# A change to a kernel

A Trainium2 kernel in raw Bass. Each change is traced through the code before it is run; then its result is given, and at the end why.

## The reference

~~~python
import numpy as np
import jax
import jax.numpy as jnp
def _softmax(x, axis=-1):
    return jax.nn.softmax(x, axis=axis)
def _gelu(x):
    return jax.nn.gelu(x, approximate=True)
def _silu(x):
    return jax.nn.silu(x)
def _sigmoid(x):
    return jax.nn.sigmoid(x)
def _layernorm(x, axis=-1, eps=1e-05):
    m = jnp.mean(x, axis=axis, keepdims=True)
    v = jnp.var(x, axis=axis, keepdims=True)
    return (x - m) / jnp.sqrt(v + eps)
def _scatter_add(tgt, idx, src, axis=0):
    return tgt.at[idx].add(src)
def _segment_sum(src, seg, n):
    return jax.ops.segment_sum(src, seg, n)
kernel_name = 'mk_adj_preln_d1_adj_r2_48ab88'
def setup_inputs(seed: int=0):
    np.random.seed(seed)
    _w = jnp.asarray
    def _rec_inputs():
        import jax
        import jax.numpy as jnp
        _gk = jax.random.key(seed)
        x = -0.0005207 + 1.001 * jax.random.normal(jax.random.fold_in(_gk, 1), (8192, 128), jnp.float32)
        _w = (1.0 + jnp.arange(8192, dtype=jnp.float32)) ** (-0.5)
        _w = _w / _w.mean()
        _pij = jnp.clip(0.00195312 * _w[:, None] * _w[None, :], 0.0, 1.0)
        _a = jax.random.uniform(jax.random.fold_in(_gk, 2), (8192, 8192)) < _pij
        adj = _a.astype(jnp.int32)
        return (x, adj)
    x, adj = _rec_inputs()
    def _L0_gnn_setup():
        import jax, jax.numpy as jnp
        import numpy as np
        ALPHA = 0.2
        NEG_INF = -9000000000000000.0
        key = jax.random.key(seed)
        k1, k2, k3, k4 = jax.random.split(key, 4)
        N, F_in, F_out = (4096, 128, 128)
        x = jax.random.normal(k1, (N, F_in), dtype=jnp.float32)
        adj = jax.random.randint(k2, (N, N), 0, 2, dtype=jnp.int32)
        W = jax.random.normal(k3, (F_in, F_out), dtype=jnp.float32) * (1.0 / np.sqrt(F_in))
        a = jax.random.normal(k4, (2 * F_out, 1), dtype=jnp.float32) * 0.05
        return {'x': x, 'adj': adj, 'W': W, 'a': a}
    _L0_gnn_all = _L0_gnn_setup()
    _L0_gnn_in = {k: v for k, v in _L0_gnn_all.items() if k in ('W', 'a')}
    del _L0_gnn_all
    return {'x': x, 'adj': adj, 'L0_gnn_W': _L0_gnn_in['W'], 'L0_gnn_a': _L0_gnn_in['a']}
def reference(x, adj, L0_gnn_W, L0_gnn_a):
    import jax
    import jax.numpy as jnp
    def _L0_gnn_ref(x, adj, W, a):
        import jax, jax.numpy as jnp
        import numpy as np
        ALPHA = 0.2
        NEG_INF = -9000000000000000.0
        h = x @ W
        F_out = h.shape[1]
        a1 = a[:F_out, 0]
        a2 = a[F_out:, 0]
        s1 = h @ a1
        s2 = h @ a2
        e = jax.nn.leaky_relu(s1[:, None] + s2[None, :], negative_slope=ALPHA)
        scores = jnp.where(adj > 0, e, NEG_INF)
        attention = jax.nn.softmax(scores, axis=1)
        h_prime = attention @ h
        return jax.nn.elu(h_prime)
    h = jnp.maximum(_layernorm(x, axis=-1), 0.0)
    x = x + _L0_gnn_ref(h, adj, L0_gnn_W, L0_gnn_a)
    return x
_drawn_inputs = setup_inputs
def setup_inputs(seed=0):
    import zlib
    import numpy as np
    out = dict(_drawn_inputs(seed))
    spreads = {}
    factors = {}
    for name, (base, spread) in spreads.items():
        noise = np.random.default_rng([zlib.crc32(name.encode()), seed]).standard_normal(out[name].shape)
        drawn = base * np.exp(spread * noise) if base else spread * noise
        out[name] = jnp.asarray(drawn.astype(out[name].dtype))
    for name, factor in factors.items():
        out[name] = (out[name] * factor).astype(out[name].dtype)
    return out
~~~

## The kernel

This version passes the check below. Parts that the changes do not touch are left out, as marked.

~~~python
import concourse.bass as bass
from concourse import mybir
from contextlib import ExitStack
dt = mybir.dt
ALU = mybir.AluOpType
ACT = mybir.ActivationFunctionType
AX = mybir.AxisListType
ALPHA = 0.2
EPS = 1e-5
TWO, SIGN = 0x40, 0x80
EDGE = TWO | SIGN
TWO4, SIGN4 = TWO * 0x01010101, SIGN * 0x01010101
FP16_TOP = 32768.0
def build(nc, x, adj, W, a, out):
    N, F = x.shape
    P = 128
    NB = N // P
    NQ = 4
    QC = N // NQ
    NH = 2
    CC = QC // NH
    NS = 4
    NT = CC // 128
    NK = 4
    NJ = NH * NT * NK
    NI = NB // 2
    CH = 2 * NH
    R = F + 1
    UW = 2 * R + 6
    CW = CC // 4
    G = NJ // NK
    XP = 4
    GP = G // XP
# ... lines 34 to 39 left out
    with ctx:
        def sb(name, shape, d):
            return ctx.enter_context(nc.sbuf_tensor(name, shape, d))
        def bank(name):
            return ctx.enter_context(nc.psum_tensor(name, [P, 512], f32))
        def sem(name):
            return ctx.enter_context(nc.semaphore(name))
# ... lines 47 to 52 left out
        s2row = sb("s2row", [P, QC], f32)
# ... lines 54 to 58 left out
        h_bound = sb("h_bound", [P, 1], f32)
        mean_h = sb("mean_h", [P, F], f32)
# ... lines 61 to 66 left out
        ident = sb("ident", [P, P], f32)
        w_sb = sb("w_sb", [P, F], f32)
# ... lines 69 to 73 left out
        small = sb("small", [P, 20], f32)
        hn_t_high = sb("hn_t_high", [P, G // 2, NK * P], f32)
        bexp = sb("bexp", [P, 2, NJ], f32)
        bscaled = sb("bscaled", [P, 2, NJ], f32)
# ... lines 78 to 95 left out
        UVR = len(uv32)
        fallback, y, ymin, yexp, positive, xres, result = [
            hn[:, i // 2, 2 * (i % 2):2 * (i % 2) + 2, :] for i in range(7)]
        early = uv_flat[:, low_start - N:low_start].bitcast(f32)
        sel = early[:, 0:NQ * P].rearrange("p (g q a) -> p g q a", g=NQ, q=NQ)
        ln = early[:, NQ * P:NQ * P + 8 * NB].rearrange("p (i b) -> p i b", b=NB)
        stats = early[:, NQ * P + 8 * NB:NQ * P + 14 * NB].rearrange("p (b i) -> p b i", i=6)
        s_turned = early[:, NQ * P + 14 * NB:NQ * P + (14 + 8 * XP) * NB].rearrange("p (j a) -> p j a", a=32)
        s1_turned, s2_turned = s_turned[:, :, 0], s_turned[:, :, 16]
        later = NQ * P + (14 + 8 * XP) * NB
        w_t, w_sq, colmean_rep, ones = [early[:, later + P * i:later + P * (i + 1)] for i in range(4)]
        sums = uv_more[:, :, :, :].rearrange("p w k f -> p (w k f)")[:, 0:2 * R]\
            .rearrange("p (i c) -> p i c", c=R)
        edge_words = [edge[:, h, :].bitcast(u32) for h in range(NH)]
        code_words = [code[:, h, :].bitcast(u32) for h in range(NH)]
        acc_plus = [bank(f"acc_plus{i}") for i in range(2)]
        acc_minus = [bank(f"acc_minus{i}") for i in range(2)]
# ... lines 113 to 116 left out
        mean_ps = acc_minus[1][:, 0:F]
        max_ps = acc_minus[1][:, F:2 * F]
        s1b_ps = acc_minus[1][:, 512 - NS * NB:512]
        HB = 4
# ... lines 121 to 126 left out
        ident_ready = sem("ident_ready")
        ones_ready = sem("ones_ready")
        weights_step = sem("weights_step")
# ... lines 130 to 144 left out
        s2row_mm = sem("s2row_mm")
        s2_copied = sem("s2_copied")
# ... lines 147 to 150 left out
        s2max_ready = sem("s2max_ready")
        bexp_ready = sem("bexp_ready")
        aexp_ready = sem("aexp_ready")
        mean_step = sem("mean_step")
        mean_mm = sem("mean_mm")
        max_mm = sem("max_mm")
        rstd_ready = sem("rstd_ready")
        s_turned_parts = sem("s_turned_parts")
        bscaled_ready = sem("bscaled_ready")
        den_high = sem("den_high")
        den_low = sem("den_low")
        h_mm = sem("h_mm")
        uv32_ready = sem("uv32_ready")
        high_ready = sem("high_ready")
        low_pool = sem("low_pool")
        low_dve = sem("low_dve")
        edge_dve = sem("edge_dve")
        signs_ready = sem("signs_ready")
        s1_fetched = sem("s1_fetched")
        code_ready = sem("code_ready")
        code_turned = sem("code_turned")
# ... lines 172 to 176 left out
        sums_ready = sem("sums_ready")
        finish_step = sem("finish_step")
        elu_exp = sem("elu_exp")
        xres_landed = sem("xres_landed")
        result_ready = sem("result_ready")
        result_stored = sem("result_stored")
        FINISH_STEPS, HALF_STEPS = 9, 8
        POOL_GROUPS = (1, 3, 5, 7, 9, 11, 13, 15)
        DVE_EVACS = (4, 8, 9, 10, 11, 12, 13, 14, 15)
        LOW_DVE = (0, 14, 15)
        block = ctx.enter_context(nc.Block())
        def parity(n, q):
            return q % 2 if isinstance(n, int) and n == 0 else q // NH
        def half(n, q):
            return q // 2 if isinstance(n, int) and n == 0 else q % NH
        def load_first(eng, q):
            for s in range(NS):
                for g in range(NQ):
                    eng.dma_start(raw_slot[q][32 * g:32 * g + 32, s, :],
                                  adj_view[g, q % 2, s // 2, s % 2, 0, :, :, CC * (q // 2):CC * (q // 2 + 1)])\
                        .then_inc(adj_landed[q], 16)
        def load_rows(eng, n, q, landed):
            for s in range(2):
                for g in (0, 2, 1, 3):
                    eng.dma_start(raw_rows[q][32 * g:32 * g + 32, s, :],
                                  adj_view[g, q // 2, q % 2, s, n, :, :, :]).then_inc(landed, 16)
        def load_xres(eng, n):
            for s in range(NS):
                eng.dma_start(xres[32 * s:32 * s + 32, :, :], x_tiles[n, s // 2, s % 2, :, :, :, :])\
                    .then_inc(xres_landed, 16)
        def store_result(eng, n):
            for s in range(NS):
                eng.dma_start(out_tiles[n, s // 2, s % 2, :, :, :, :], result[32 * s:32 * s + 32, :, :])\
                    .then_inc(result_stored, 16)
        def store_half(eng, par, parts):
            for s in parts:
                eng.dma_start(out_tiles[NI - 1, s // 2, s % 2, :, :, par, :], result[32 * s:32 * s + 32, par, :])\
                    .then_inc(result_stored, 16)
        def load_x(eng, i, quarters, landed):
            for g in quarters:
                eng.dma_start(x_sb[:, i, g, :, :], x_quarters[g, :, i, :, :])\
                    .then_inc(landed, 16)
        def by_set(gr):
            return hn_t_parts[gr // GP].rearrange("f t (k n) -> f k t n", k=NK)[:, gr % GP, :, :]\
                .rearrange("f t (g b) -> f t g b", g=NQ)
        def by_node(bank_):
            return bank_[:, :].rearrange("f (g t b) -> f t g b", g=NQ, t=NK)
        def by_quarter(row, parts):
            return row.rearrange("p (g t) -> p g t", g=NQ)[:, :, NK * XP * parts[0]:NK * XP * (parts[-1] + 1)]
        def pool_groups(gr):
            return len([g for g in POOL_GROUPS if g <= gr])
        def wait_normalised(eng, gr):
            eng.wait_ge(hn_act, gr + 1 - pool_groups(gr))
            if pool_groups(gr):
                eng.wait_ge(hn_pool, pool_groups(gr))
        def evacs_dve(gr):
            return len([g for g in DVE_EVACS if g <= gr])
        def wait_evacuated(eng, gr):
            if evacs_dve(gr):
                eng.wait_ge(evac_dve, evacs_dve(gr))
            if gr + 1 > evacs_dve(gr):
                eng.wait_ge(evac_act, gr + 1 - evacs_dve(gr))
        def lows_dve(gr):
            return len([g for g in LOW_DVE if g <= gr])
        def lows_pool(gr):
            return 2 * (gr + 1) - lows_dve(gr)
        def den_columns(h, column):
            sets = slice(NJ // NH * h, NJ // NH * (h + 1))
            return uv[:, sets, :].rearrange("p j (w c) -> p j w c", c=UW)[:, :, :, column]
        def den_values(h):
            return bexp[:, :, NJ // NH * h:NJ // NH * (h + 1)].rearrange("p w j -> p j w")
        def low_part(eng, gr, w):
            lo = uv[:, NK * gr:NK * gr + NK, UW * w + R:UW * w + R + F]
            hi = uv[:, NK * gr:NK * gr + NK, UW * w:UW * w + F]
            return eng.tensor_tensor(lo, uv32[gr % UVR][w], hi, ALU.subtract)
        @block.sync
        def _(sp):
            for g in range(NQ):
                load_x(sp, 0, (g,), x_started[g])
            sp.dma_start(w_sb[:, :], W).then_inc(w_landed, 16)
            for i in range(2):
                sp.dma_start(a_sb[:, i:i + 1], a[i * F:(i + 1) * F, :]).then_inc(w_landed, 16)
            for g in range(NQ):
                load_x(sp, 1, (g,), x_followed[g])
            for i in range(2, XP):
                load_x(sp, i, range(NQ), x_landed[i])
            for q in range(CH):
                load_first(sp, q)
            for q in range(CH):
                sp.wait_ge(edge_dve, q + 1)
                load_rows(sp, 1, q, adj_landed[q])
            sp.wait_ge(low_pool, lows_pool(G - 1))
            sp.wait_ge(low_dve, lows_dve(G - 1))
            load_xres(sp, 0)
            with sp.Fori(2, NI) as n:
                sp.wait_ge(result_ready, n - 1)
                store_result(sp, n - 2)
                load_xres(sp, n - 1)
            sp.wait_ge(result_ready, NI - 1)
            store_result(sp, NI - 2)
            load_xres(sp, NI - 1)
            sp.wait_ge(result_ready, NI)
            store_half(sp, 0, range(NS))
            sp.wait_ge(result_ready, NI + 1)
            store_half(sp, 1, (0, 1))
            sp.wait_ge(result_stored, 16 * NS * (NI + 1))
        @block.gpsimd
        def _(pool):
            pool.memset(ident[:, :], 0.0).then_inc(ident_ready, 1)
            pool.wait_ge(ident_ready, 1)
            pool.affine_select(out=ident[:, :], in_=ident[:, :], compare_op=ALU.not_equal, fill=1.0,
                               base=0, pattern=[[-1, P]], channel_multiplier=1).then_inc(ident_ready, 1)
            pool.wait_ge(ident_ready, 2)
            for g in range(NQ):
                for q in range(NQ):
                    pool.tensor_copy(sel[:, g, q, :].rearrange("p (e l) -> p e l", l=4),
                                     ident[:, 32 * g:32 * g + 32].rearrange("p (l e) -> p e l", l=4))\
                        .then_inc(ident_ready, 1)
            for gr in POOL_GROUPS:
                pool.wait_ge(rstd_ready, gr // GP + 1)
                if gr >= 4:
                    pool.wait_ge(turned, gr - 3)
                for g in range(NQ):
                    b = NQ * gr + g
                    ins = pool.tensor_scalar(hn[:, gr % 4, g, :], x_sb[:, gr // GP, g, gr % GP, :], ln[:, 7, b:b + 1],
                                             ln[:, 3, b:b + 1], ALU.mult, ALU.add)
                ins.then_inc(hn_pool, 1)
            def refill(n, q):
                pool.wait_ge(edge_dve, CH * n + q - CH + 1)
                load_rows(pool, n, q, adj_landed_pool[q])
            def den_lows(h):
                pool.wait_ge(den_high, h + 1)
                pool.tensor_tensor(den_columns(h, R + F), den_values(h), den_columns(h, F), ALU.subtract)\
                    .then_inc(den_low, 1)
            for gr in range(G):
                if gr % NT == 0:
                    den_lows(gr // NT)
                for w in range(1 if gr in LOW_DVE else 2):
                    pool.wait_ge(high_ready, 2 * gr + w + 1)
                    low_part(pool, gr, w).then_inc(low_pool, 1)
            with pool.Fori(2, NI) as n:
                for q in range(CH):
                    refill(n, q)
        @block.scalar
        def _(act):
            def signs(n, q, groups):
                c = CH * n + q
                h, slot = half(n, q), q % 2
                looped = not isinstance(n, int)
                if groups[0] == 0 and (looped or c >= 2):
                    act.wait_ge(code_turned, c - 1)
                    if looped and q % NH == 0:
                        act.wait_ge(s1_fetched, 2 * n - 3 + parity(n, q))
                for s in groups:
                    bias = s1_now[:, parity(n, q), s:s + 1] if looped else s1bias_at(n, q, s)
                    act.activation(code[:, slot, s * CC:(s + 1) * CC], s2row[:, h * CC:(h + 1) * CC],
                                   ACT.Sign, bias=bias).then_inc(signs_ready, 1)
            def fetch_s1(n, par):
                act.activation(s1_now[:, par:par + 1, :], s1bias[:, bass.ds(2 * n + par, 1), :], ACT.Copy)\
                    .then_inc(s1_fetched, 1)
            def chunk(n, q):
                signs(n, q, range(NS))
            def s1bias_at(n, q, s):
                b = 2 * n + parity(n, q)
                return s1bias[:, bass.ds(b, 1), s:s + 1].rearrange("p b s -> p (b s)")
            def scale_plus(pair, par):
                first = isinstance(pair, int) and pair == 0
                act.wait_ge(chunk_summed, CH * pair + (3 + par if first else NH * par + NH))
                act.wait_ge(pair_factors, pair + 1)
                act.activation(scaled_plus[:, par, :], acc_plus[par][:, 0:2 * R], ACT.Copy,
                               scale=a_now[:, par:par + 1]).then_inc(plus_scaled, 1)
            def fetch_factors(pair):
                act.activation(a_now[:, :], a_plus[:, bass.ds(2 * pair, 2)], ACT.Copy)\
                    .then_inc(pair_factors, 1)
            def elu_exponential(pair):
                act.wait_ge(finish_step, FINISH_STEPS * pair + 8)
                act.activation(yexp[:, :, :], ymin[:, :, :], ACT.Exp).then_inc(elu_exp, 1)
            def last_exponential(par):
                act.wait_ge(finish_step, FINISH_STEPS * (NI - 1) + HALF_STEPS * par + 7)
                act.activation(yexp[:, par, :], ymin[:, par, :], ACT.Exp).then_inc(elu_exp, 1)
            def root(i):
                part = slice(i * NB // XP, (i + 1) * NB // XP)
                act.wait_ge(var_ready, i + 1)
                act.activation(ln[:, 2, part], ln[:, 1, part], ACT.Sqrt).then_inc(root_ready, 1)
            def normalise(gr):
                act.wait_ge(rstd_ready, gr // GP + 1)
                if gr >= 4:
                    act.wait_ge(turned, gr - 3)
                for g in range(NQ):
                    b = NQ * gr + g
                    ins = act.activation(hn[:, gr % 4, g, :], x_sb[:, gr // GP, g, gr % GP, :], ACT.Identity,
                                         scale=ln[:, 7, b:b + 1], bias=ln[:, 3, b:b + 1])
                ins.then_inc(hn_act, 1)
            def evacuate(gr):
                act.wait_ge(turned, gr + 1)
                act.activation(by_set(gr), by_node(work[gr % 4]), ACT.Relu,
                               accum_out=colsum[:, gr:gr + 1]).then_inc(evac_act, 1)
            def s2_rows(i):
                act.wait_ge(s2row_mm, i + 1)
                act.activation(s2row[:, 512 * i:512 * (i + 1)].rearrange("p (m b k) -> p m b k", k=NK, b=32),
                               s2row_ps[:, :].rearrange("p (m k b) -> p m b k", k=NK, b=32),
                               ACT.Copy).then_inc(s2_copied, 1)
            def spread_wa():
                act.wait_ge(pe_weights, 3)
                act.activation(wa_rep[:, 0:32].rearrange("p (i o) -> p i o", i=2),
                               misc_ps[:, 128:130].rearrange("p (i o) -> p i o", o=1).to_broadcast([P, 2, 16]),
                               ACT.Copy).then_inc(wa_ready, 1)
                act.activation(wa_rep[:, 32:64], misc_ps[:, 129:130].to_broadcast([P, 32]), ACT.Copy)\
                    .then_inc(wa_ready, 1)
# ... lines 386 to 402 left out
            root(3)
            act.wait_ge(weights_step, 3)
            act.activation(small[:, 3:4], small[:, 2:3], ACT.Sqrt, scale=float(F)).then_inc(bound_root, 1)
            normalise(10)
            normalise(12)
            normalise(14)
            act.wait_ge(minus_one, 1)
            act.activation(small[:, 11:12], small[:, 7:8], ACT.Exp)
            s2_rows(1)
            act.wait_ge(s1bias_ready, 1)
            act.wait_ge(s2_copied, 2)
            signs(0, 0, (0, 1, 2, 3))
            def den_highs(h):
                act.wait_ge(bexp_ready, 3)
                act.activation(den_columns(h, F), den_values(h), ACT.Copy).then_inc(den_high, 1)
            def s1_columns():
                act.wait_ge(s1bias_ready, 2)
                for s in range(NS):
                    rows = slice(32 * s, 32 * s + 32)
                    ins = act.activation(s1col[rows, :], s1bias[rows, :, s], ACT.Copy)
                ins.then_inc(s1col_ready, 1)
            def row_factors():
                act.wait_ge(s1col_ready, 1)
                for i in range(2):
                    act.activation(zmax[:, i, :], s1col[:, :], ACT.Relu, scale=(2 * i - 1) * (1.0 - ALPHA),
                                   bias=small[:, 18 + i:19 + i]).then_inc(zmax_ready, 1)
                act.wait_ge(zmax_ready, 2)
                act.activation(a_plus[:, :], zmax[:, 0, :], ACT.Exp, scale=-1.0).then_inc(aexp_ready, 1)
                act.activation(a_minus[:, :], zmax[:, 1, :], ACT.Exp, scale=-1.0).then_inc(aexp_ready, 1)
            def high_parts(gr):
                for w in range(2):
                    act.wait_ge(uv32_ready, 2 * gr + w + 1)
                    act.activation(uv[:, NK * gr:NK * gr + NK, UW * w:UW * w + F],
                                   uv32[gr % UVR][w], ACT.Copy).then_inc(high_ready, 1)
            act.wait_ge(s_turned_parts, XP)
            act.wait_ge(s2_step, 2)
            act.activation(bexp[:, 0, :], s2_turned, ACT.Exp, bias=small[:, 16:17]).then_inc(bexp_ready, 1)
            act.activation(bexp[:, 1, :], s2_turned, ACT.Exp, bias=small[:, 17:18],
                           scale=ALPHA).then_inc(bexp_ready, 1)
            act.wait_ge(weights_step, 6)
            act.wait_ge(bexp_ready, 2)
            act.activation(bscaled[:, :, :], bexp[:, :, :], ACT.Copy, scale=small[:, 8:9]).then_inc(bscaled_ready, 1)
            act.wait_ge(bscaled_ready, 1)
            act.activation(bexp[:, :, :], bexp[:, :, :], ACT.Copy, scale=FP16_TOP).then_inc(bexp_ready, 1)
            den_highs(0)
            high_parts(0)
            s2_rows(2)
            signs(0, 1, (0,))
            high_parts(1)
            signs(0, 1, (1,))
            high_parts(2)
            s2_rows(3)
            signs(0, 1, (2, 3))
            high_parts(3)
            high_parts(4)
            signs(0, 2, (0,))
            high_parts(5)
            signs(0, 2, (1, 2))
            high_parts(6)
            signs(0, 2, (3,))
            high_parts(7)
            act.wait_ge(h_mm, G // 2)
# ... lines 465 to 492 left out
            def iteration(n):
                fetch_factors(n - 1)
                scale_plus(n - 1, 0)
                fetch_s1(n, 0)
                chunk(n, 0)
                chunk(n, 1)
                fetch_s1(n, 1)
                chunk(n, 2)
                scale_plus(n - 1, 1)
                chunk(n, 3)
                elu_exponential(n - 1)
# ... lines 504 to 506 left out
            fetch_factors(NI - 1)
            scale_plus(NI - 1, 0)
            last_exponential(0)
            scale_plus(NI - 1, 1)
            last_exponential(1)
            act.wait_ge(result_ready, NI + 1)
            store_half(act, 1, (2, 3))
        @block.vector
        def _(dve):
            dve.memset(ones[:, :], 1.0).then_inc(ones_ready, 1)
            dve.memset(small[:, 7:8], -1.0).then_inc(minus_one, 1)
            for i, factor in enumerate((-1.0, -ALPHA, ALPHA - 1.0, 1.0 - ALPHA)):
                dve.memset(small[:, 12 + i:13 + i], factor).then_inc(minus_one, 1)
            step = [0]
            taken = [0] * (XP + 1)
            def statistics(i, count):
                for k in range(taken[i], min(taken[i] + count, NQ * GP) if i < XP else 0):
                    g, m = k // GP, k % GP
                    if i < 2 and m == 0:
                        dve.wait_ge((x_started, x_followed)[i][g], 16)
                    elif i >= 2 and k == 0:
                        dve.wait_ge(x_landed[i], 16 * NQ)
                    dve.bn_stats(stats[:, NQ * (GP * i + m) + g, :], x_sb[:, i, g, m, :]).then_inc(stats_taken, 1)
                    taken[i] = k + 1
            def after(ins, ahead, count=1):
                step[0] += 1
                ins.then_inc(stats_step, 1)
                statistics(ahead, count)
                dve.wait_ge(stats_step, step[0])
            def variances(i):
# ... lines 537 to 548 left out
                dve.scalar_tensor_tensor(ln[:, 1, part], ln[:, 5, part], 1.0 / F, ln[:, 6, part],
                                         ALU.mult, ALU.add).then_inc(var_ready, 1)
                statistics(ahead, 3)
            def inverse_roots(i):
# ... lines 553 to 561 left out
                dve.scalar_tensor_tensor(ln[:, 3, part], ln[:, 0, part], -0.5, ln[:, 7, part],
                                         ALU.mult, ALU.mult).then_inc(rstd_ready, 1)
            def evacuate(groups):
                for gr in groups:
                    dve.wait_ge(turned, gr + 1)
                    dve.tensor_scalar(by_set(gr), by_node(work[gr % 4]), 0.0, None, ALU.max, ALU.add,
                                      accum_out=colsum[:, gr:gr + 1]).then_inc(evac_dve, 1)
            def weights():
                dve.wait_ge(w_landed, 48)
                dve.tensor_tensor(w_sq, w_sb[:, :], w_sb[:, :], ALU.mult).then_inc(weights_step, 1)
                dve.wait_ge(pe_weights, 1)
                dve.tensor_copy(w_t, misc_ps[:, 0:F]).then_inc(weights_step, 1)
            def weights_largest():
                dve.wait_ge(pe_weights, 3)
                dve.wait_ge(wa_ready, 2)
                dve.reduce_max(small[:, 2:3], misc_ps[:, 256:256 + F], AX.X).then_inc(weights_step, 1)
            def bound():
                dve.wait_ge(bound_root, 1)
                dve.tensor_scalar(h_bound[:, :], small[:, 3:4], 1e-30, None, ALU.max).then_inc(weights_step, 1)
                dve.wait_ge(weights_step, 4)
                dve.reciprocal(small[:, 6:7], h_bound[:, :]).then_inc(weights_step, 1)
                dve.wait_ge(weights_step, 5)
                dve.tensor_scalar(small[:, 8:9], small[:, 6:7], FP16_TOP, None, ALU.mult).then_inc(weights_step, 1)
            def s1_copy(parts):
                dve.wait_ge(s1_spread_mm, 2 if parts[0] else 1)
                dve.tensor_copy(by_quarter(s1bias[:, :, :].rearrange("p b s -> p (b s)"), parts),
                                by_quarter(s1b_ps, parts)).then_inc(s1bias_ready, 1)
            def s2_largest():
                dve.wait_ge(s_turned_parts, XP)
                dve.reduce_max(small[:, 0:1], s2_turned, AX.X).then_inc(s2_step, 1)
            def s2_shifts():
                dve.wait_ge(max_mm, 1)
                dve.reduce_max(small[:, 1:2], max_ps, AX.X).then_inc(s2max_ready, 1)
                dve.wait_ge(s2max_ready, 1)
                dve.wait_ge(minus_one, 5)
                dve.tensor_scalar(small[:, 16:20], small[:, 12:16], small[:, 1:2], None, ALU.mult).then_inc(s2_step, 1)
            def s_turn(i):
                dve.wait_ge(s_mm, i + 1)
                dve.transpose(s_turned[:, 16 * i:16 * (i + 1), :],
                              s_ps[i % 2][:, :].rearrange("p (j b) -> p j b", b=32))\
                    .then_inc(s_turned_parts, 1)
            def first_edges(q, parts=1, part=0):
                dve.wait_ge(adj_landed[q], 256)
                if q >= 2:
                    dve.wait_ge(code_ready, q - 1)
                columns = slice(NS * CC // parts * part, NS * CC // parts * (part + 1))
                ins = dve.tensor_scalar(edge[:, q % 2, columns],
                                        raw_slot[q].rearrange("p s c -> p (s c)")[:, columns],
                                        0.0, float(EDGE), ALU.is_gt, ALU.mult)
                if part == parts - 1:
                    ins.then_inc(edge_dve, 1)
            def edges(n, par, slots=(0, 1)):
                for s2 in slots:
# ... lines 615 to 621 left out
                    dve.tensor_scalar(edge[:, :, 2 * s2 * CC:(2 * s2 + 2) * CC].rearrange("p h (s c) -> p s h c", c=CC),
                                      raw_rows[q].rearrange("p s (h c) -> p s h c", c=CC),
                                      0.0, float(EDGE), ALU.is_gt, ALU.mult).then_inc(edge_dve, 1)
            def codes(n, q):
                c = CH * n + q
                slot = q % 2
                dve.wait_ge(edge_dve, c + 1 if isinstance(n, int) and n == 0 else CH * n + q // 2 * 2 + 2)
                dve.wait_ge(signs_ready, NS * c + NS)
                dve.scalar_tensor_tensor(code_words[slot], code_words[slot], TWO4, edge_words[slot],
                                         ALU.bitwise_xor, ALU.bitwise_and).then_inc(code_ready, 1)
            def masks(n, q, first=False):
                c = CH * n + q
                slot = q % 2
                dve.wait_ge(code_ready, c + 1)
                if not first:
                    dve.wait_ge(chunk_summed, c - 1)
                dve.transpose(plus[:, slot, :].rearrange("p (t s a) -> p s t a", s=NS, a=32),
                              code_words[slot].rearrange("p (s t b) -> p s t b", s=NS, b=32))\
                    .then_inc(code_turned, 1)
                dve.wait_ge(code_turned, c + 1)
                dve.tensor_scalar(minus[:, slot, :], plus[:, slot, :], SIGN4, 1,
                                  ALU.bitwise_and, ALU.logical_shift_right).then_inc(masks_ready, 1)
            def chunk(n, q):
                codes(n, q)
                masks(n, q)
            def add_minus(b, par):
                dve.wait_ge(plus_scaled, b + 1)
                dve.scalar_tensor_tensor(both[:, par, :], acc_minus[par][:, 0:2 * R], a_minus[:, bass.ds(b, 1)],
                                         scaled_plus[:, par, :], ALU.mult, ALU.add).then_inc(both_added, 1)
                dve.wait_ge(both_added, b + 1)
                dve.tensor_tensor(sums[:, par, :], both[:, par, 0:R], both[:, par, R:2 * R],
                                  ALU.add).then_inc(sums_ready, 1)
# ... lines 654 to 675 left out
            def put_result(pair, first=False):
                base = FINISH_STEPS * pair
                dve.wait_ge(xres_landed, 16 * NS * pair + 16 * NS)
                dve.scalar_tensor_tensor(positive[:, :, :], y[:, :, :], 0.0, xres[:, :, :],
                                         ALU.max, ALU.add).then_inc(finish_step, 1)
                dve.wait_ge(finish_step, base + 9)
                dve.wait_ge(elu_exp, pair + 1)
                if not first:
                    dve.wait_ge(result_stored, 16 * NS * pair)
                dve.scalar_tensor_tensor(result[:, :, :], yexp[:, :, :], -1.0, positive[:, :, :],
                                         ALU.add, ALU.add).then_inc(result_ready, 1)
            def finish_last(par):
# ... lines 688 to 703 left out
                dve.scalar_tensor_tensor(y[:, par, :], sums[:, par, 0:F], rscale[:, half], fallback[:, par, :],
                                         ALU.mult, ALU.add).then_inc(finish_step, 1)
                dve.wait_ge(finish_step, base + 6)
                dve.tensor_scalar(ymin[:, par, :], y[:, par, :], 0.0, None, ALU.min).then_inc(finish_step, 1)
                if par == 0:
                    dve.wait_ge(xres_landed, 16 * NS * NI)
                    dve.wait_ge(result_stored, 16 * NS * (NI - 1))
                dve.scalar_tensor_tensor(positive[:, par, :], y[:, par, :], 0.0, xres[:, par, :],
                                         ALU.max, ALU.add).then_inc(finish_step, 1)
                dve.wait_ge(finish_step, base + 8)
                dve.wait_ge(elu_exp, NI + par)
                dve.scalar_tensor_tensor(result[:, par, :], yexp[:, par, :], -1.0, positive[:, par, :],
                                         ALU.add, ALU.add).then_inc(result_ready, 1)
            def column_means():
                wait_evacuated(dve, G - 1)
                dve.reduce_sum(colmean[:, :], colsum[:, :], AX.X).then_inc(mean_step, 1)
                dve.wait_ge(mean_step, 1)
                dve.tensor_scalar(colmean_rep, ones[:, :], colmean[:, :], 1.0 / N,
                                  ALU.mult, ALU.mult).then_inc(mean_step, 1)
            variances(0)
            inverse_roots(0)
# ... lines 725 to 735 left out
            evacuate((9,))
            first_edges(0, 2, 0)
            evacuate((10,))
            evacuate((11,))
            s_turn(1)
            evacuate((12,))
            evacuate((13,))
            bound()
            s1_copy((0,))
            evacuate((14,))
            evacuate((15,))
            first_edges(0, 2, 1)
            s_turn(2)
            s_turn(3)
            s2_largest()
            column_means()
            s2_shifts()
            def scaled_factors(gr):
                dve.wait_ge(h_mm, gr + 1)
                if gr >= UVR:
                    dve.wait_ge(low_pool, lows_pool(gr - UVR))
                    dve.wait_ge(low_dve, lows_dve(gr - UVR))
                h4 = work[gr % HB][:, :].rearrange("p (k f) -> p k f", k=NK)
                for w in range(2):
                    factor = bscaled[:, w, NK * gr:NK * gr + NK].rearrange("p (k o) -> p k o", o=1)\
                        .to_broadcast([P, NK, F])
                    dve.tensor_tensor(uv32[gr % UVR][w], h4, factor, ALU.mult).then_inc(uv32_ready, 1)
            def low(gr):
                dve.wait_ge(high_ready, 2 * gr + 2)
                low_part(dve, gr, 1).then_inc(low_dve, 1)
            dve.wait_ge(bscaled_ready, 1)
            scaled_factors(0)
            codes(0, 0)
            masks(0, 0, first=True)
            s1_copy((1, 2, 3))
            low(0)
            scaled_factors(1)
            scaled_factors(2)
            first_edges(1)
            scaled_factors(3)
            dve.wait_ge(mean_mm, 1)
            dve.tensor_copy(mean_h[:, :], mean_ps).then_inc(mean_step, 1)
            codes(0, 1)
            scaled_factors(4)
            masks(0, 1, first=True)
            scaled_factors(5)
            scaled_factors(6)
            first_edges(2)
            scaled_factors(7)
            scaled_factors(8)
            codes(0, 2)
            scaled_factors(9)
            masks(0, 2)
            first_edges(3)
            scaled_factors(10)
            scaled_factors(11)
            scaled_factors(12)
            codes(0, 3)
            scaled_factors(13)
# ... lines 795 to 826 left out
        def _(pe):
            pe.wait_ge(w_landed, 48)
            pe.wait_ge(ident_ready, 2)
            pe.transpose(misc_ps[:, 0:F], w_sb[:, :], ident[:, :]).then_inc(pe_weights, 1)
            pe.wait_ge(weights_step, 2)
            pe.matmul(misc_ps[:, 256:256 + F], ones[:, :], w_sq, start=True, stop=True)\
                .then_inc(pe_weights, 1)
            pe.matmul(misc_ps[:, 128:130], w_t, a_sb[:, :], start=True, stop=True).then_inc(pe_weights, 1)
            def sets_of(i):
                part = hn_t_low if i < 2 else hn_t_high[:, :, :]
                sets = part.rearrange("f m (k g b) -> f g (m k) b", k=NK, g=NQ)
                return sets[:, :, NK * GP * (i % 2):NK * GP * (i % 2 + 1), :]
            def s_along(i):
                wait_evacuated(pe, GP * i + GP - 1)
                pe.wait_ge(wa_ready, 2)
                if i >= 2:
                    pe.wait_ge(s_turned_parts, i - 1)
                for g in range(NQ):
                    ins = pe.matmul(s_ps[i % 2][32 * g:32 * g + 32, :], wa_rep[:, 0:32], sets_of(i)[:, g, :, :],
                                    start=True, stop=True)
                ins.then_inc(s_mm, 1)
            def s2row_along(i):
                if i:
                    pe.wait_ge(s2_copied, i)
                for g in range(NQ):
                    ins = pe.matmul(s2row_ps[32 * g:32 * g + 32, :], wa_rep[:, 32:64], sets_of(i)[:, g, :, :],
                                    start=True, stop=True)
                ins.then_inc(s2row_mm, 1)
            def s1_spread(parts):
                pe.wait_ge(s_turned_parts, parts[-1] + 1)
                if parts[0]:
                    pe.wait_ge(s2max_ready, 1)
                pe.wait_ge(ident_ready, 2 + NQ * NQ)
                turned_parts = s1_turned[:, 4 * NS * parts[0]:4 * NS * (parts[-1] + 1)]
                for g in range(NQ):
                    ins = pe.matmul(by_quarter(s1b_ps, parts)[:, g, :], sel[:, g, :, :].rearrange("p q a -> p (q a)"),
                                    turned_parts.rearrange("p (t s r) -> p t r s", s=NS, r=2), start=True, stop=True)
                ins.then_inc(s1_spread_mm, 1)
            def largest_spread():
                pe.wait_ge(s2_step, 1)
                pe.wait_ge(s1bias_ready, 1)
                pe.matmul(max_ps, small[:, 0:1].to_broadcast([P, P]), ident[:, :], start=True, stop=True)\
                    .then_inc(max_mm, 1)
            def h_group(gr):
                if gr >= HB:
                    pe.wait_ge(uv32_ready, 2 * (gr - HB) + 2)
                for k in range(NK):
                    ins = pe.matmul(work[gr % HB][:, P * k:P * (k + 1)], hn_t[gr][:, P * k:P * (k + 1)],
                                    w_sb[:, :], start=True, stop=True)
                ins.then_inc(h_mm, 1)
            for gr in range(G):
# ... lines 878 to 890 left out
                if gr == 13:
                    pe.wait_ge(weights_step, 3)
                    s1_spread((0,))
            s_along(2)
            s_along(3)
            h_group(0)
            largest_spread()
            h_group(1)
            s2row_along(2)
            s1_spread((1, 2, 3))
            h_group(2)
            h_group(3)
            plus8 = [plus[:, i, :].bitcast(dt.float8e4).rearrange("p (t i k) -> p t k i", t=NT, k=NK)
                     for i in range(2)]
            minus8 = [minus[:, i, :].bitcast(dt.float8e4).rearrange("p (t i k) -> p t k i", t=NT, k=NK)
                      for i in range(2)]
            def products(par, slot, gr):
                for k in range(NK):
                    j = NK * gr + k
                    ends = dict(start=(j == 0), stop=(j == NJ - 1))
                    pe.matmul(acc_plus[par][:, 0:2 * R], plus8[slot][:, gr % NT, k, :], uv[:, j, 0:2 * R], **ends)
                    ins = pe.matmul(acc_minus[par][:, 0:2 * R], minus8[slot][:, gr % NT, k, :],
                                    uv[:, j, UW:UW + 2 * R], **ends)
                return ins
            def chunk(n, q):
                pe.wait_ge(masks_ready, CH * n + q + 1)
                pe.ldweights(uv[:, 0, 0:P], tile_position=(0, 0))
                for t in range(NT):
                    ins = products(q // NH, q % 2, NT * (q % NH) + t)
                ins.then_inc(chunk_summed, 1)
            BEHIND = 4
            def first_products(par, gr):
                pe.wait_ge(low_pool, lows_pool(gr))
                pe.wait_ge(low_dve, lows_dve(gr))
                if gr % NT == 0:
                    pe.wait_ge(den_low, gr // NT + 1)
                    pe.wait_ge(masks_ready, 2 * (gr // NT) + par + 1)
                ins = products(par, par, gr)
                if gr % NT == NT - 1:
                    ins.then_inc(chunk_summed, 1)
            def first_half(gr):
                h_group(gr + HB)
                first_products(0, gr)
            first_half(0)
            pe.wait_ge(mean_step, 2)
            pe.wait_ge(s1bias_ready, 2)
            pe.matmul(mean_ps, colmean_rep, w_sb[:, :], start=True, stop=True).then_inc(mean_mm, 1)
            first_half(1)
            s2row_along(3)
            for gr in range(2, BEHIND):
                first_half(gr)
            pe.wait_ge(mean_step, 3)
            pe.wait_ge(s2_copied, XP)
            for gr in range(BEHIND, NT):
                first_half(gr)
# ... lines 946 to 954 left out
            with pe.Fori(1, NI) as n:
                for q in range(CH):
                    if q % NH == 0:
                        pe.wait_ge(both_added, 2 * n + q // NH - 1)
                    chunk(n, q)
_INS = ['x', 'adj', 'L0_gnn_W', 'L0_gnn_a']
def kernel(**inputs):
# ... lines 962 to 966 left out
    for name in _INS:
        arr = _np.ascontiguousarray(inputs[name])
        arrays[f"in_{name}_dram"] = arr
        args.append(nc.dram_tensor(f"in_{name}_dram", arr.shape, mybir.dt.from_np(arr.dtype),
                                   kind="ExternalInput").ap())
    args.append(nc.dram_tensor("out_dram", tuple(inputs['x'].shape), dt.float32, kind="ExternalOutput").ap())
# ... lines 973 to 976 left out
~~~

## The check

Each version is built for the chip and then run in the instruction-level simulator with its race detector on. The run must end, and the outputs must be finite and agree with the reference within bounds. A version can fail by a data race, a semaphore race, a deadlock, NaN or inf, wrong values, a read of memory that it has not written, or a refusal by the build. The simulator fills memory that was never written with NaN and refuses most reads of bytes that still belong to an earlier tile. The race detector takes semaphore waits and drains, with what follows from them, as order. Queue order serves between TensorE's matmuls and transposes, except in the row-tile case below; on another engine it does not order a compute instruction's write after an earlier compute instruction's read, whatever the distance. It also counts as data races, when nothing orders them, two engines on one PSUM bank and 32-partition quadrant, reads included; two matmuls from different row tiles of one tiling mode into one bank and quadrant; and two Pool instructions in which different Q7 cores both read or both write the same 16 partitions, the cores being counted from each operand's start partition. A wait on an engine's compute instruction covers its earlier compute instructions. Most reads of SBUF or PSUM bytes last written under another tensor's name are refused, padding included.

## Change 1, to the kernel above

~~~diff
--- before.py
+++ after.py
@@ -103,7 +103,7 @@
         s_turned = early[:, NQ * P + 14 * NB:NQ * P + (14 + 8 * XP) * NB].rearrange("p (j a) -> p j a", a=32)
         s1_turned, s2_turned = s_turned[:, :, 0], s_turned[:, :, 16]
         later = NQ * P + (14 + 8 * XP) * NB
-        w_t, w_sq, colmean_rep, ones = [early[:, later + P * i:later + P * (i + 1)] for i in range(4)]
+        w_t, w_sq, colmean_rep, ones, minus_ident = [early[:, later + P * i:later + P * (i + 1)] for i in range(5)]
         sums = uv_more[:, :, :, :].rearrange("p w k f -> p (w k f)")[:, 0:2 * R]\
             .rearrange("p (i c) -> p i c", c=R)
         edge_words = [edge[:, h, :].bitcast(u32) for h in range(NH)]
@@ -156,7 +156,8 @@
         max_mm = sem("max_mm")
         rstd_ready = sem("rstd_ready")
         s_turned_parts = sem("s_turned_parts")
-        bscaled_ready = sem("bscaled_ready")
+        w_bounded = sem("w_bounded")
+        den_scaled = sem("den_scaled")
         den_high = sem("den_high")
         den_low = sem("den_low")
         h_mm = sem("h_mm")
@@ -180,10 +181,11 @@
         xres_landed = sem("xres_landed")
         result_ready = sem("result_ready")
         result_stored = sem("result_stored")
+        result_stored_pool = sem("result_stored_pool")
         FINISH_STEPS, HALF_STEPS = 9, 8
         POOL_GROUPS = (1, 3, 5, 7, 9, 11, 13, 15)
         DVE_EVACS = (4, 8, 9, 10, 11, 12, 13, 14, 15)
-        LOW_DVE = (0, 14, 15)
+        LOW_DVE = (0, 8, 14, 15)
         block = ctx.enter_context(nc.Block())
         def parity(n, q):
             return q % 2 if isinstance(n, int) and n == 0 else q // NH
@@ -208,10 +210,10 @@
             for s in range(NS):
                 eng.dma_start(out_tiles[n, s // 2, s % 2, :, :, :, :], result[32 * s:32 * s + 32, :, :])\
                     .then_inc(result_stored, 16)
-        def store_half(eng, par, parts):
+        def store_half(eng, par, parts, stored):
             for s in parts:
                 eng.dma_start(out_tiles[NI - 1, s // 2, s % 2, :, :, par, :], result[32 * s:32 * s + 32, par, :])\
-                    .then_inc(result_stored, 16)
+                    .then_inc(stored, 16)
         def load_x(eng, i, quarters, landed):
             for g in quarters:
                 eng.dma_start(x_sb[:, i, g, :, :], x_quarters[g, :, i, :, :])\
@@ -244,7 +246,7 @@
             sets = slice(NJ // NH * h, NJ // NH * (h + 1))
             return uv[:, sets, :].rearrange("p j (w c) -> p j w c", c=UW)[:, :, :, column]
         def den_values(h):
-            return bexp[:, :, NJ // NH * h:NJ // NH * (h + 1)].rearrange("p w j -> p j w")
+            return bscaled[:, :, NJ // NH * h:NJ // NH * (h + 1)].rearrange("p w j -> p j w")
         def low_part(eng, gr, w):
             lo = uv[:, NK * gr:NK * gr + NK, UW * w + R:UW * w + R + F]
             hi = uv[:, NK * gr:NK * gr + NK, UW * w:UW * w + F]
@@ -276,10 +278,11 @@
             store_result(sp, NI - 2)
             load_xres(sp, NI - 1)
             sp.wait_ge(result_ready, NI)
-            store_half(sp, 0, range(NS))
+            store_half(sp, 0, range(NS), result_stored)
             sp.wait_ge(result_ready, NI + 1)
-            store_half(sp, 1, (0, 1))
-            sp.wait_ge(result_stored, 16 * NS * (NI + 1))
+            store_half(sp, 1, (0, 1), result_stored)
+            sp.wait_ge(result_stored, 16 * NS * (NI + 1) - 16)
+            sp.wait_ge(result_stored_pool, 16)
         @block.gpsimd
         def _(pool):
             pool.memset(ident[:, :], 0.0).then_inc(ident_ready, 1)
@@ -292,6 +295,7 @@
                     pool.tensor_copy(sel[:, g, q, :].rearrange("p (e l) -> p e l", l=4),
                                      ident[:, 32 * g:32 * g + 32].rearrange("p (l e) -> p e l", l=4))\
                         .then_inc(ident_ready, 1)
+            pool.tensor_scalar(minus_ident, ident[:, :], -1.0, None, ALU.mult).then_inc(ident_ready, 1)
             for gr in POOL_GROUPS:
                 pool.wait_ge(rstd_ready, gr // GP + 1)
                 if gr >= 4:
@@ -301,6 +305,8 @@
                     ins = pool.tensor_scalar(hn[:, gr % 4, g, :], x_sb[:, gr // GP, g, gr % GP, :], ln[:, 7, b:b + 1],
                                              ln[:, 3, b:b + 1], ALU.mult, ALU.add)
                 ins.then_inc(hn_pool, 1)
+            pool.wait_ge(weights_step, 6)
+            pool.tensor_scalar(w_sb[:, :], w_sb[:, :], small[:, 8:9], None, ALU.mult).then_inc(w_bounded, 1)
             def refill(n, q):
                 pool.wait_ge(edge_dve, CH * n + q - CH + 1)
                 load_rows(pool, n, q, adj_landed_pool[q])
@@ -317,6 +323,8 @@
             with pool.Fori(2, NI) as n:
                 for q in range(CH):
                     refill(n, q)
+            pool.wait_ge(result_ready, NI + 1)
+            store_half(pool, 1, (3,), result_stored_pool)
         @block.scalar
         def _(act):
             def signs(n, q, groups):
@@ -413,7 +421,7 @@
             act.wait_ge(s2_copied, 2)
             signs(0, 0, (0, 1, 2, 3))
             def den_highs(h):
-                act.wait_ge(bexp_ready, 3)
+                act.wait_ge(den_scaled, 1)
                 act.activation(den_columns(h, F), den_values(h), ACT.Copy).then_inc(den_high, 1)
             def s1_columns():
                 act.wait_ge(s1bias_ready, 2)
@@ -435,15 +443,13 @@
                     act.activation(uv[:, NK * gr:NK * gr + NK, UW * w:UW * w + F],
                                    uv32[gr % UVR][w], ACT.Copy).then_inc(high_ready, 1)
             act.wait_ge(s_turned_parts, XP)
+            act.wait_ge(s2max_ready, 1)
+            act.activation(bexp[:, 0, :], s2_turned, ACT.Exp, bias=small[:, 1:2]).then_inc(bexp_ready, 1)
             act.wait_ge(s2_step, 2)
-            act.activation(bexp[:, 0, :], s2_turned, ACT.Exp, bias=small[:, 16:17]).then_inc(bexp_ready, 1)
             act.activation(bexp[:, 1, :], s2_turned, ACT.Exp, bias=small[:, 17:18],
                            scale=ALPHA).then_inc(bexp_ready, 1)
-            act.wait_ge(weights_step, 6)
             act.wait_ge(bexp_ready, 2)
-            act.activation(bscaled[:, :, :], bexp[:, :, :], ACT.Copy, scale=small[:, 8:9]).then_inc(bscaled_ready, 1)
-            act.wait_ge(bscaled_ready, 1)
-            act.activation(bexp[:, :, :], bexp[:, :, :], ACT.Copy, scale=FP16_TOP).then_inc(bexp_ready, 1)
+            act.activation(bscaled[:, :, :], bexp[:, :, :], ACT.Copy, scale=FP16_TOP).then_inc(den_scaled, 1)
             den_highs(0)
             high_parts(0)
             s2_rows(2)
@@ -451,8 +457,8 @@
             high_parts(1)
             signs(0, 1, (1,))
             high_parts(2)
+            signs(0, 1, (2, 3))
             s2_rows(3)
-            signs(0, 1, (2, 3))
             high_parts(3)
             high_parts(4)
             signs(0, 2, (0,))
@@ -510,12 +516,12 @@
             scale_plus(NI - 1, 1)
             last_exponential(1)
             act.wait_ge(result_ready, NI + 1)
-            store_half(act, 1, (2, 3))
+            store_half(act, 1, (2,), result_stored)
         @block.vector
         def _(dve):
             dve.memset(ones[:, :], 1.0).then_inc(ones_ready, 1)
             dve.memset(small[:, 7:8], -1.0).then_inc(minus_one, 1)
-            for i, factor in enumerate((-1.0, -ALPHA, ALPHA - 1.0, 1.0 - ALPHA)):
+            for i, factor in enumerate((1.0, ALPHA, 1.0 - ALPHA, ALPHA - 1.0)):
                 dve.memset(small[:, 12 + i:13 + i], factor).then_inc(minus_one, 1)
             step = [0]
             taken = [0] * (XP + 1)
@@ -591,7 +597,7 @@
                 dve.reduce_max(small[:, 0:1], s2_turned, AX.X).then_inc(s2_step, 1)
             def s2_shifts():
                 dve.wait_ge(max_mm, 1)
-                dve.reduce_max(small[:, 1:2], max_ps, AX.X).then_inc(s2max_ready, 1)
+                dve.tensor_reduce(small[:, 1:2], max_ps, AX.X, ALU.min).then_inc(s2max_ready, 1)
                 dve.wait_ge(s2max_ready, 1)
                 dve.wait_ge(minus_one, 5)
                 dve.tensor_scalar(small[:, 16:20], small[:, 12:16], small[:, 1:2], None, ALU.mult).then_inc(s2_step, 1)
@@ -739,17 +745,17 @@
             evacuate((11,))
             s_turn(1)
             evacuate((12,))
-            evacuate((13,))
             bound()
             s1_copy((0,))
+            evacuate((13,))
             evacuate((14,))
             evacuate((15,))
-            first_edges(0, 2, 1)
             s_turn(2)
             s_turn(3)
             s2_largest()
             column_means()
             s2_shifts()
+            first_edges(0, 2, 1)
             def scaled_factors(gr):
                 dve.wait_ge(h_mm, gr + 1)
                 if gr >= UVR:
@@ -757,24 +763,25 @@
                     dve.wait_ge(low_dve, lows_dve(gr - UVR))
                 h4 = work[gr % HB][:, :].rearrange("p (k f) -> p k f", k=NK)
                 for w in range(2):
-                    factor = bscaled[:, w, NK * gr:NK * gr + NK].rearrange("p (k o) -> p k o", o=1)\
+                    factor = bexp[:, w, NK * gr:NK * gr + NK].rearrange("p (k o) -> p k o", o=1)\
                         .to_broadcast([P, NK, F])
                     dve.tensor_tensor(uv32[gr % UVR][w], h4, factor, ALU.mult).then_inc(uv32_ready, 1)
             def low(gr):
                 dve.wait_ge(high_ready, 2 * gr + 2)
                 low_part(dve, gr, 1).then_inc(low_dve, 1)
-            dve.wait_ge(bscaled_ready, 1)
+            dve.wait_ge(w_bounded, 1)
+            dve.wait_ge(bexp_ready, 2)
             scaled_factors(0)
             codes(0, 0)
+            scaled_factors(1)
             masks(0, 0, first=True)
+            low(0)
             s1_copy((1, 2, 3))
-            low(0)
-            scaled_factors(1)
             scaled_factors(2)
             first_edges(1)
             scaled_factors(3)
             dve.wait_ge(mean_mm, 1)
-            dve.tensor_copy(mean_h[:, :], mean_ps).then_inc(mean_step, 1)
+            dve.tensor_scalar(mean_h[:, :], mean_ps, h_bound[:, :], 1.0 / FP16_TOP, ALU.mult, ALU.mult).then_inc(mean_step, 1)
             codes(0, 1)
             scaled_factors(4)
             masks(0, 1, first=True)
@@ -785,6 +792,7 @@
             scaled_factors(8)
             codes(0, 2)
             scaled_factors(9)
+            low(8)
             masks(0, 2)
             first_edges(3)
             scaled_factors(10)
@@ -865,9 +873,12 @@
             def largest_spread():
                 pe.wait_ge(s2_step, 1)
                 pe.wait_ge(s1bias_ready, 1)
-                pe.matmul(max_ps, small[:, 0:1].to_broadcast([P, P]), ident[:, :], start=True, stop=True)\
+                pe.wait_ge(ident_ready, 3 + NQ * NQ)
+                pe.matmul(max_ps, small[:, 0:1].to_broadcast([P, P]), minus_ident, start=True, stop=True)\
                     .then_inc(max_mm, 1)
             def h_group(gr):
+                if gr == 0:
+                    pe.wait_ge(w_bounded, 1)
                 if gr >= HB:
                     pe.wait_ge(uv32_ready, 2 * (gr - HB) + 2)
                 for k in range(NK):
@@ -900,6 +911,7 @@
             s1_spread((1, 2, 3))
             h_group(2)
             h_group(3)
+            s2row_along(3)
             plus8 = [plus[:, i, :].bitcast(dt.float8e4).rearrange("p (t i k) -> p t k i", t=NT, k=NK)
                      for i in range(2)]
             minus8 = [minus[:, i, :].bitcast(dt.float8e4).rearrange("p (t i k) -> p t k i", t=NT, k=NK)
@@ -933,10 +945,10 @@
                 first_products(0, gr)
             first_half(0)
             pe.wait_ge(mean_step, 2)
+            pe.wait_ge(w_bounded, 1)
             pe.wait_ge(s1bias_ready, 2)
             pe.matmul(mean_ps, colmean_rep, w_sb[:, :], start=True, stop=True).then_inc(mean_mm, 1)
             first_half(1)
-            s2row_along(3)
             for gr in range(2, BEHIND):
                 first_half(gr)
             pe.wait_ge(mean_step, 3)
~~~

### Trace

1. Hunks in order.
- `minus_ident` is a fifth 128-column view in `early`.
- `bscaled_ready` is replaced by `w_bounded` and `den_scaled`; `result_stored_pool` is new; `LOW_DVE` gains 8.
- `store_half` takes its semaphore. SP's last wait changes.
- `den_values` reads `bscaled`.
- Pool gains the `minus_ident` write, an in-place scaling of `w_sb`, and one final store.
- ACT: `bexp`/`bscaled` are recomputed with other factors, `den_highs` waits on `den_scaled`, and `s2_rows(3)` follows `signs(0, 1, (2, 3))`.
- DVE: signs of `small[12:16]` flip, the max becomes a min, several calls move, `low(8)` is added, `mean_h` is rescaled.
- PE: `largest_spread` uses `minus_ident`, waits on `w_bounded` appear, `s2row_along(3)` moves up.

2. Space for `minus_ident`. N=8192, NB=64, P=128, XP=4. `early` is 8192 two-byte elements, so 4096 fp32. `later` = 512 + 46*64 = 3456; the fifth view is 3968..4096. It fits exactly, ending at `low_start`.

3. Does a later `uv` write hit `minus_ident` before PE reads it? One set of `uv` is 2*UW = 528 halves and `den_highs(0)` covers sets 0..31. The definition of `low_start` is left out; with the low half of `hn_t` starting at set 48 (48 * 528 = 25344), the view lies in set 47. The printed gate before the later groups is `act.wait_ge(h_mm, G // 2)`: h_group(7), which PE issues after `largest_spread`. Pool's and DVE's later writes follow `den_high` or `high_ready`. The PE read is covered.

4. `ident_ready` counts: 2, then 16 copies, then 1, so 19 = `3 + NQ * NQ`. `s1_spread` still waits for 18; all increments come from Pool's compute instructions, and a wait on an engine's compute instruction covers its earlier compute instructions. Pool reads `ident` after its own wait for 2, and each operand starts at partition 0, so each core keeps its 16 partitions.

5. In-place `w_sb`. Who else reads it? DVE's `w_sq` precedes `weights_step` 1, and PE's transpose precedes `pe_weights` 1, which DVE awaits before step 2. Pool waits for 6, which covers both and also `small[:, 8:9]`. h_group(0) awaits `w_bounded`, and the mean matmul comes after it on PE. Every reader is ordered.

6. Is there a cycle through `w_bounded`? Pool needs `bound()`, which needs `bound_root`, which ACT issues before normalise(10), with `weights_step` 3 earlier. DVE's evacuate(12) needs turned 13, which needs Pool groups up to 11 and ACT up to 12. None needs `w_bounded`.

7. `s1_copy((0,))` now precedes evacuate(13). It needs `s1_spread_mm` 1, issued by PE at gr 13 after `weights_step` 3 and `s_turned_parts` 1. DVE's s_turn(1) has passed by then. The turn of group 13 is partly left out; the printed helpers ask evacuations only through group 7 for s_along(1). Nothing printed needs evacuate(13) first.

8. Arithmetic. `max_ps[m,n]` = -small0[n]; the min is -max. Times (1, ALPHA, 1-ALPHA, ALPHA-1) gives the former `small[16:20]`. `bias=small[:, 1:2]` is -max after `s2max_ready` 1. W is scaled by FP16_TOP/h_bound, so h*bexp equals the former h*bscaled; `bscaled` = bexp*FP16_TOP equals the former final bexp. `mean_h` is multiplied by h_bound/FP16_TOP, undoing W's scale, and DVE has waited for `h_bound` by `weights_step` 4. The values are preserved.

9. Is `tensor_reduce(small, max_ps, AX.X, ALU.min)` accepted in that argument order? It mirrors `reduce_max(out, in, AX.X)`. The builder's signature is not visible, so nothing rests on it.

10. Waits that left with the `bscaled` block: ACT's `weights_step` 6 and its own `bscaled_ready`. ACT no longer reads `small[8]`, and no second write of `bexp` remains. ACT's `bscaled` write follows `bexp_ready` 2; DVE awaits the same. `den_highs` awaits `den_scaled` 1. Pool reads `bscaled` after `den_high`, which covers ACT's earlier write.

11. Bank of `acc_minus[1]`. s1 part 0 is copied before `max_mm` (`s1bias_ready` 1), max is reduced before `s1_spread((1,2,3))` (`s2max_ready`), and the second copy precedes the mean matmul (`s1bias_ready` 2). The chain holds with the copy moved behind `low(0)`. PE reaches `s1_spread((1,2,3))` without needing `low(0)`.

12. `s2row_along(3)` awaits `s2_copied` 3, from s2_rows(2), after high_parts(0), which needs only h_group(0) and scaled_factors(0). No cycle. The bank was already live beside par-0 products, and `s2_copied` XP is still awaited later.

13. `low(8)` on DVE needs `high_ready` 18: ACT's high_parts(8), behind `h_mm` 8 (first_half(3)) and `uv32_ready` 18 (already issued). masks(0, 2), behind it on DVE, is needed by PE only at group 8 (`masks_ready` 3). ACT's signs(0,3) needs `code_turned` 2, from masks(0,1). Lines between are left out. `lows_dve(8)` = 2 matches low(0), low(8). scaled_factors(1) before low(0), and (9) before low(8), require UVR of at least 2; its value is not printed.

14. `s2_rows(3)` moved. Who reads s2row[1536:2048]? `signs(0, 2, (0,))`, half 1. Formerly signs(0,1,(2,3)) followed the write, `signs_ready` 8 was awaited by codes(0,1), then scaled_factors(4) raised `uv32_ready` to 10, awaited by high_parts(4). Now that increment precedes the write.

15. What still orders it? high_parts(3) awaits 8, high_parts(4) awaits 10, signs awaits `code_turned` 1; none follows `s2_copied` 4. What remains is ACT queue order with four ACTIVATEs between. The check denies queue order to a write after an earlier read "whatever the distance"; this is a read after a write at distance four. The Trainium skill describes stale same-engine reads for consecutive Vector ops, and for a ScalarE accumulator output read by the next op; one intervening Vector op removes it. That leans towards safe but does not settle the detector's rule, so it stays the main risk.

16. Stores. `result_stored` reaches 64*(NI-1) + 64 + 48 = 64*(NI+1) - 16, as SP awaits, plus 16 on Pool's own semaphore. All four parts of half 1 are stored: 0 and 1 by SP, 2 by ACT, 3 by Pool, each after `result_ready` NI+1.

17. Remaining moves. `first_edges(0, 2, 1)` is still before codes(0,0), which awaits `edge_dve` 1. signs(0,1) uses only half 0 of s2row.

18. Weighing: counts, values and waits hold. The riskiest new access is `signs(0, 2, (0,))` reading `s2row` behind `s2_rows(3)` on ACT, closed only by queue order and the four ACTIVATEs of high_parts(3) and (4). Should that not count as order, it would be a data race. The forecast is a pass, with that doubt and the unprinted UVR.

Verdict before the run: it passes the check (chance of passing: 62 in 100).

### Result

The version failed with a data race.

~~~text
RaceCondition: Single-core race (core 0)
READ(s2row) without proper synchronization with prior op WRITE(s2row) which is Activation instruction #69, but this READ is only synchronized with Activation instructions through #68.
Prior Instruction I-677 : ACT Activation wait:S[s2row_mm]>=4 out=[dt.float32@s2row_set+1536:[[2048, 128], [1, 512]]] in=[dt.float32@acc_plus1_set:[[512, 128], [128, 4], [1, 32], [32, 4]], 0, 1, 0] func=ActivationFunctionType.Copy  update:S[s2_copied]++1
Current Instruction I-687 : ACT Activation wait:S[code_turned]>=1 out=[dt.int8@code_set:[[8192, 128], [1, 1024]]] in=[dt.float32@s2row_set+1024:[[2048, 128], [1, 1024]], dt.float32@s1bias_set:[[256, 128], [1, 1]], 1, 0] func=ActivationFunctionType.Sign  update:S[signs_ready]++1
~~~

## Trying a fix

Steps 14 and 15 found it: I-677, `s2_rows(3)` (ACT #69), writes `s2row` from 1536; I-687, `signs(0, 2, (0,))`, reads 1024 to 2048, synchronized only through #68. The repair tried is to supply `s2_copied` 4 at that reader, keeping the moved `s2_rows(3)` where it is.

~~~diff
--- before.py
+++ after.py
@@ -462,4 +462,5 @@
             high_parts(3)
             high_parts(4)
+            act.wait_ge(s2_copied, XP)
             signs(0, 2, (0,))
             high_parts(5)
~~~

With `XP` = 4, the new wait holds the read of `s2row` until all four copies are complete. ACT issues the fourth copy earlier in its own queue, so the wait cannot close a cycle: `s2row_along(3)` needs only `s2_copied` 3. Later `signs` calls follow the same wait. No count or space changes. The remaining doubt is a fault that the race hid, such as one at `low(8)` with the unprinted `UVR`. A pass is expected. Chance of passing: 86 in 100.

The patched version passed the check.

The run confirms that waiting for `s2_copied` 4 removes the reported race and that nothing else in the check fails; the patched version was not run on a chip. The wait cures the fault at the reader that needs it. `s2_rows(3)` stays in its new place.

## Why change 1 failed

The rule is the check's: semaphore waits and drains, with what follows from them, are order, and queue order serves between TensorE's matmuls and transposes, except in the check's row-tile case (one tiling mode, one bank and quadrant). The message shows that ACT's queue did not order this read after the write, with four ACTIVATEs between, so the read needed a wait or a drain that covers the write. Before the change the chain of step 14 supplied it, because `signs(0, 1, (2, 3))` came after the write.

Harm on a chip is unsettled. The Trainium skill reports a ScalarE accumulator output read stale as the next op's `scale` operand. Here four ACTIVATEs stand between, so harm looks unlikely, but it is not ruled out.

The trace in hindsight. Steps 14 and 15 found the exact pair and the lost chain, and counted the four ACTIVATEs correctly. Step 15 then went wrong: "That leans towards safe but does not settle the detector's rule". It weighed a VectorE measurement about one intervening op against a question of the detector, and read "whatever the distance", said of a write after a read, as leaving the opposite case open.

The check names semaphore waits and drains as order and grants queue order between TensorE instructions, so queue order on ACT could not be counted on. Listing ACT's waits from `s2_rows(3)` to `signs(0, 2, (0,))` gives `uv32_ready` 7 to 10 and `code_turned` 1. The latest ACT increment behind any of them is `signs_ready` 8, issued before the write. Step 18 was therefore wrong that the waits hold, and it ranked the race as a doubt. Its other doubt, the unprinted UVR, did not show in the run of the patched version.

To carry over. When a producer on an engine other than TensorE moves later past an instruction whose semaphore used to carry its completion round through another engine, recompute what each wait or drain before a consumer on the same engine still covers. If none covers the producer, do not count on instructions in between: here the race detector reported the pair with four ACTIVATEs between them.
